# A change to a kernel

A Trainium2 kernel in raw Bass. Each change is traced through the code before it is run; then its result is given, and at the end why.

## The inputs

From the reference program:

~~~python
kernel_name = 'mk_lm_tower_d1_tok_ids1024_r4_e9320c'
~~~

The reference program's inputs, by name, type and shape:

~~~text
x: int32 [8, 1024]
L0_tok_embed: float32 [65536, 64]
L0_tok_proj_w: float32 [256, 64]
L0_tok_scale: float32 []
L0_attn_Wq_down: float32 [256, 1024]
L0_attn_Wk_down: float32 [256, 1024]
L0_attn_Wv_down: float32 [256, 1024]
L0_attn_Wq_up_c: float32 [64, 8]
L0_attn_Wq_up_e: float32 [64, 8]
L0_attn_Wk_up_c: float32 [64, 8]
L0_attn_Wk_up_e: float32 [64, 8]
L0_attn_Wv_up: float32 [64, 16]
L0_attn_Wc: float32 [256, 256]
L0_ffn_gate_w: float32 [8, 256]
L0_ffn_we_gate: float32 [8, 256, 256]
L0_ffn_we_up: float32 [8, 256, 256]
L0_ffn_we_down: float32 [8, 256, 256]
L0_ffn_ws_gate: float32 [512, 256]
L0_ffn_ws_up: float32 [512, 256]
L0_ffn_ws_down: float32 [256, 512]
~~~

## The kernel

This version passes the check below. Parts that the changes do not touch are left out, as marked.

~~~python
from contextlib import ExitStack
import numpy as np
import concourse.bass as bass
from concourse import mybir
ALU = mybir.AluOpType
ACT = mybir.ActivationFunctionType
AX = mybir.AxisListType
F32 = mybir.dt.float32
BF16 = mybir.dt.bfloat16
I32 = mybir.dt.int32
U32 = mybir.dt.uint32
P = 128
BANK = 512
B, T, C = 8, 1024, 256
N = B * T
DIM = 64
H, DH, HALF = 16, 16, 8
LAT = 64
KT = C // P
TILES = T // P
# ... lines 21 to 24 left out
UH = 4
UB = H // UH
UNITS = B * UB
PARTS = 3
AUG = 6 * DH
VW = DH + 1
E, EI, TOPK = 8, 256, 2
CAP = 2560
# ... lines 33 to 35 left out
FILL = E * CAP // UNITS
MASKED = -1e30
assert CAP == -(-5 * N * TOPK // (4 * E))
class Steps:
    def __init__(self, sem, names, free=1):
        self.sem, self.free, self.per = sem, free, len(names)
        self.at = {name: n + 1 for n, name in enumerate(names)}
        assert len(self.at) == self.per
    def by(self, name, run=0):
        return run * self.per + (self.at[name] + self.free)
    def before(self, run):
        return run * self.per + self.free
    def end(self, run=0):
        return run * self.per + (self.per + self.free)
class Moves:
    def __init__(self, sem, per=1, free=1):
        self.sem, self.per, self.free = sem, per, free
    def by(self, run, n=None):
        return run * (16 * self.per) + 16 * (self.free + (self.per if n is None else n))
    def before(self, run):
        return self.by(run, 0)
def prepare(nc, io, keep):
    with ExitStack() as ctx:
        sb = lambda name, shape, dt=F32: ctx.enter_context(nc.sbuf_tensor(name, shape, dt))
        sem = lambda name: ctx.enter_context(nc.semaphore(name))
# ... lines 61 to 66 left out
        identf = sb("identf_p", [P, P])
        down_t = sb("down_t", [P, 3, H // 2, C])
        up = sb("up", [P, 3, 2, 3 * HALF])
        ps = ctx.enter_context(nc.psum_tensor("ps_prepare", [P, 8, BANK], F32))
# ... lines 71 to 144 left out
        def _(pe):
# ... lines 146 to 160 left out
STEPS = [(c, j) for c in range(2) for j in range(4 * (c + 1))]
NS = len(STEPS)
# ... lines 163 to 167 left out
def alone(eng, sem, value, waited):
    eng.wait_ge(sem, value)
    if not isinstance(value, int):
        eng.sem_inc(waited, 1)
def at_first(x):
    return isinstance(x, int) and x == 0
def towers(nc, io, keep):
    with ExitStack() as ctx:
        sb = lambda name, shape, dt=F32: ctx.enter_context(nc.sbuf_tensor(name, shape, dt))
        sem = lambda name: ctx.enter_context(nc.semaphore(name))
        st = ctx.enter_context(nc.psum_tensor("st", [P, 4, BANK], F32))
        sm = ctx.enter_context(nc.psum_tensor("sm", [P, 3, BANK], F32))
        pv = ctx.enter_context(nc.psum_tensor("pv", [P, BANK], F32))
        identf, maskf = sb("identf", [P, P]), sb("maskf", [P, P])
        identb, maskb = sb("identb", [P, P], BF16), sb("maskb", [P, P], BF16)
        proj, scale = sb("proj", [P, C]), sb("scale", [P, 1])
# ... lines 184 to 195 stand in the diff
        embT = small[:, 0:T]
# ... lines 197 to 204 stand in the diff
        prob = sb("prob", [P, 4, 2, BANK])
        mx = sb("mx", [P, UH, len(MAX_BLOCKS)])
        nmax = sb("nmax", [P, UH, TILES])
        m_parts, m_res = sb("m_parts", [UH * TILES, PARTS, P], BF16), sb("m_res", [UH * TILES, P])
# ... lines 209 to 225 stand in the diff
        parts_stored = [Moves(sem("q_parts_stored"), 4), Moves(sem("k_parts_stored"), 4)]
        v_moved = Steps(sem("v_moved"), ["0", "1"])
        aug_loaded = [Moves(sem(f"aug{q}_loaded"), 9) for q in range(UB)]
        m_pe = Steps(sem("max_pe"), [f"m{k}" for k in range(MAXES)] + ["t"])
        m_dve = Steps(sem("max_dve"), [f"m{k}" for k in range(MAXES)] + ["cp", "mn", "hi", "res", "mid", "lo"])
        m_stored, m_loaded = Moves(sem("m_stored")), Moves(sem("m_loaded"))
        zeroed = Moves(sem("queues_zeroed"), UNITS)
        a_st = Steps(sem("scores"), [f"{n}" for n in range(2 * NS)])
        a_exp = Steps(sem("exps"), [f"{n}" for n in range(2 * NS)], free=2)
        a_mask = Steps(sem("masked"), [f"{2 * s + p}" for s in DIAG for p in range(2)])
        a_pv = Steps(sem("summed"), [f"{s}" for s in range(NS)], free=2)
        a_out = Steps(sem("sums_kept"), ["0", "1"])
        b_pe = Steps(sem("back_pe"), [f"yt{t}" for t in range(TILES)] + [f"z{n}" for n in range(4)]
                     + [f"w{k}" for k in range(4)] + [f"p{n}" for n in range(4)] + ["gate"])
        b_act = Steps(sem("back_act"), ["z0", "z2", "ln", "rs", "p0", "p2"])
        b_dve = Steps(sem("back_dve"), [f"{a}{t}" for t in range(TILES) for a in ("rc", "y")] + ["z1", "z3"]
# ... lines 242 to 265 stand in the diff
                             (scale[:], io["scale"]), (w_out[:], io["w_out"].rearrange("(k p) c -> p k c", p=P)),
# ... lines 267 to 283 stand in the diff
                            parts[:, side, y_]).then_inc(parts_stored[side].sem, 16)
            def load_aug(b, q):
                for side in range(2):
                    alone(sp, parts_stored[side].sem, parts_stored[side].by(b), waited_sp)
                heads = slice(UH * q, UH * (q + 1))
# ... lines 289 to 300 left out
            def maxima():
# ... lines 302 to 304 left out
            def attend(u, b, q, left):
                alone(sp, a_st.sem, a_st.before(u), waited_sp)
                if left >= 3:
# ... lines 308 to 366 stand in the diff
                readers = ("rc", "t1", "t2")
                for s in range(4):
                    c, side = divmod(s, 2)
# ... lines 370 to 391 left out
                    pe.wait_ge(m_dve.sem, m_dve.by("res", u - 1))
# ... lines 393 to 401 left out
            def maxima():
# ... lines 403 to 408 left out
            def attend(u, b, q, left):
                pe.wait_ge(m_loaded.sem, m_loaded.by(u))
                if q == 0:
# ... lines 412 to 419 stand in the diff
                    n = 2 * s + p
                    pe.wait_ge(a_exp.sem, a_exp.by(str(n), u) - 2)
                    for x in range(2):
                        hh = 2 * p + x
                        ins = pe.matmul(st[:, hh, off:BANK], ka[0:AUG + PARTS, q, hh, P * j:P * (j + 1)],
# ... lines 425 to 444 left out
                for s in range(NS):
                    blocks = [k for k in range(MAX_PER * s, MAX_PER * (s + 1)) if left >= 2]
                    for p in range(2):
# ... lines 448 to 450 left out
                        for k in blocks[p:p + 1]:
                            max_block(u + 2, (q + 2) % UB, k)
                    if s:
                        sums(s - 1)
# ... lines 455 to 461 stand in the diff
                    if t >= 4:
                        pe.wait_ge(b_dve.sem, b_dve.by(f"y{t - 4}", b))
                    for g in range(4):
                        ins = pe.transpose(st[:, t % 4, P * g:P * (g + 1)], yT_raw[:, g, P * t:P * (t + 1)], identf[:])
                    ins.then_inc(b_pe.sem, 1)
                for n in range(4):
                    half, ct = divmod(n, 2)
                    pe.wait_ge(b_dve.sem, b_dve.by(f"y{4 + n if n < 2 else 7}", b))
                    for q in range(4):
                        ins = pe.transpose(st[:, n, P * q:P * (q + 1)], y[:, 4 * half + q, P * ct:P * (ct + 1)], identf[:])
                    ins.then_inc(b_pe.sem, 1)
                pe.wait_ge(b_act.sem, b_act.by("z2", b))
                pe.wait_ge(b_dve.sem, b_dve.by("z3", b))
                for k in range(4):
                    for q in range(2):
                        t = 2 * k + q
                        for ct in range(KT):
# ... lines 479 to 524 stand in the diff
                for s in range(4):
                    c, side = divmod(s, 2)
# ... lines 527 to 568 stand in the diff
                nc.gpsimd.tensor_copy(row_of[:], keep["index"][:, bass.ds(b * TILES, TILES)]).then_inc(row_of_ready.sem, 1)
            def gather(b, tiles):
                alone(pool, row_of_ready.sem, row_of_ready.end(b), waited_pool)
                for t in tiles:
                    nc.gpsimd.indirect_dma_start(
# ... lines 574 to 597 stand in the diff
                for s in range(NS):
                    c, j = STEPS[s]
                    if s in DIAG:
                        off = P * j - BANK * c
                        for p in range(2):
                            n = 2 * s + p
                            alone(pool, a_exp.sem, a_exp.by(str(n), u), waited_pool)
                            at = prob[:, n % 4, :, off:off + P]
# ... lines 606 to 639 stand in the diff
                dve.wait_ge(steps.sem, steps.by("n1", run))
                tt(tmp[:], tmp[:], var[:], ALU.mult).then_inc(steps.sem, 1)
                dve.wait_ge(steps.sem, steps.by("n2", run))
                ts(tmp[:], tmp[:], -0.5, 1.5, ALU.mult, ALU.add).then_inc(steps.sem, 1)
# ... lines 644 to 655 stand in the diff
                for s in range(4):
# ... lines 657 to 677 stand in the diff
            def move_v(b):
                dve.wait_ge(f_act.sem, f_act.end(b))
                out = v[:, :, 0:H * VW].rearrange("p t (h d) -> p t h d", d=VW)
                for k in range(2):
                    tiles = slice(4 * k, 4 * k + 4)
# ... lines 683 to 699 left out
                dve.wait_ge(m_dve.sem, m_dve.by("res", u))
# ... lines 701 to 703 left out
            def maxima():
# ... lines 705 to 708 left out
                        max_end(0)
            def attend(u, b, q, left):
# ... lines 711 to 722 stand in the diff
                    blocks = [k for k in range(MAX_PER * s, MAX_PER * (s + 1)) if left >= 2]
                    for k in blocks[:2]:
# ... lines 725 to 734 stand in the diff
                    if t >= 2:
                        dve.wait_ge(b_dve.sem, b_dve.by(f"y{t - 2}", b))
                    nc.vector.reciprocal(rden[:, t % 2, :], src[:, :, DH]).then_inc(b_dve.sem, 1)
# ... lines 738 to 743 stand in the diff
                    nc.vector.tensor_copy(yT[:, ct, BANK * half:BANK * (half + 1)], st[:, n, :]).then_inc(b_dve.sem, 1)
                dve.wait_ge(h_loaded.sem, h_loaded.by(b))
                for k in range(4):
# ... lines 747 to 767 stand in the diff
        sb = lambda name, shape, dt=F32: ctx.enter_context(nc.sbuf_tensor(name, shape, dt))
        sem = lambda name: ctx.enter_context(nc.semaphore(name))
# ... lines 770 to 777 left out
        before, ones = sb("r_before", [P, P]), sb("r_ones", [P, P])
        ps = ctx.enter_context(nc.psum_tensor("ps_route", [P, 2, BANK], F32))
# ... lines 780 to 785 left out
        def _(sp):
# ... lines 787 to 791 left out
        def _(act):
# ... lines 793 to 795 left out
        def _(pe):
# ... lines 797 to 801 left out
        def _(dve):
            ts, tt, red = nc.vector.tensor_scalar, nc.vector.tensor_tensor, nc.vector.tensor_reduce
            steps = [0]
# ... lines 805 to 855 left out
            link(nc.vector.tensor_copy(keep["gather"][:], slot[:]))
# ... lines 857 to 873 left out
        sb = lambda name, shape, dt=F32: ctx.enter_context(nc.sbuf_tensor(name, shape, dt))
        sem = lambda name: ctx.enter_context(nc.semaphore(name))
# ... lines 876 to 878 left out
        identf = sb("identf_e", [P, P])
# ... lines 880 to 900 left out
        const_loaded = sem("const_e_loaded")
        waited_sp, waited_pool = sem("waited_sp_e"), sem("waited_pool_e")
# ... lines 903 to 924 left out
        def in_order(eng, first_half, expert_run, second_half):
            with eng.Fori(0, RUNS) as i:
                first_half(i)
            with eng.Fori(0, E // 2 - 1) as r:
                expert_run(r, False)
            expert_run(E // 2 - 1, True)
            with eng.Fori(0, RUNS - 1) as i:
                second_half(i, False)
            second_half(RUNS - 1, True)
# ... lines 934 to 946 left out
                sp.dma_start(xs[:, x], keep["x2T"].rearrange("p k (n t) -> n p k t", t=CH)[2 * run + x]).then_inc(xs_loaded[x].sem, 16)
            def load_hs(run, x):
                sp.dma_start(hs[:, x], chunk_of(keep["h2"])[2 * run + x]).then_inc(hs_loaded[x].sem, 16)
# ... lines 950 to 966 left out
                sp.dma_start(row[:, t % SRING], tiles_of(keep["x2"])[i * RS + t]).then_inc(row_loaded[t % SRING].sem, 16)
# ... lines 968 to 976 left out
                sp.dma_start(xg[:, x % 2], queue_of(keep["queue"])[r * ITEMS + x]).then_inc(xg_loaded[x % 2].sem, 16)
# ... lines 978 to 1046 left out
            def gather(i, tiles):
                nc.gpsimd.tensor_copy(idx[:, 0:tiles], keep["gather"][:, bass.ds(i * RG, tiles), :]).then_inc(idx_ready.sem, 1)
                alone(pool, idx_ready.sem, idx_ready.by("copied", i + RUNS), waited_pool)
                for t in range(tiles):
                    k = t % RING
                    alone(pool, combined.sem, combined.by(f"{t}", i) - RING, waited_pool)
                    for n in range(TOPK):
                        nc.gpsimd.indirect_dma_start(
                            out=g_row[:, k, n], out_offset=None, in_=keep["expert_out"],
                            in_offset=bass.IndirectOffsetOnAxis(ap=idx[:, t, n:n + 1], axis=0),
                        ).then_inc(gathered[k].sem, 16)
                for k in range(RING):
                    if k < tiles:
                        n = len(range(k, tiles, RING))
                        alone(pool, gathered[k].sem, gathered[k].by(i, TOPK * n), waited_pool)
# ... lines 1062 to 1237 left out
        sb = lambda name, shape, dt=F32: ctx.enter_context(nc.sbuf_tensor(name, shape, dt))
        keep = {
            "h": dram("h_rows", [N, C]), "h2": dram("h2_rows", [N, C]),
            "x2": dram("x2_rows", [N, C]), "x2T": dram("x2_cols", [P, KT, N]),
            "parts": dram("qk_parts", [B, 2, PARTS, 2, P, T], BF16),
            "max": dram("max_parts", [UNITS, PARTS, UH * TILES, P], BF16),
            "logits": dram("logits", [B, P, TILES, E]), "queue": dram("queues", [E * CAP, C]),
# ... lines 1245 to 1259 left out
    cols = lambda a: np.ascontiguousarray(np.repeat(a.T, H, axis=0).astype(f))
# ... lines 1261 to 1271 left out
    before = np.concatenate([flat[:1], flat[:-1]])
    t = lambda x, *axes: np.ascontiguousarray(np.transpose(np.asarray(x), axes or None))
    side = lambda *x: np.ascontiguousarray(np.concatenate([np.asarray(v) for v in x], axis=1))
# ... lines 1275 to 1296 left out
~~~

## The check

Each version is built for the chip and then run in the instruction-level simulator with its race detector on. The run must end, and the outputs must be finite and agree with the reference within bounds. A version can fail by a data race, a semaphore race, a deadlock, NaN or inf, wrong values, a read of memory that it has not written, or a refusal by the build. The simulator fills memory that was never written with NaN and refuses most reads of bytes that still belong to an earlier tile.

## Change 1, to the kernel above

~~~diff
--- before.py
+++ after.py
@@ -184,12 +184,12 @@
         w_out, w_gate = sb("w_out", [P, KT, C]), sb("w_gate", [P, KT, E])
         cos, sin = sb("cos", [P, T]), sb("sin", [P, T])
         emb = sb("emb", [P, TILES, P])
+        hx = sb("hx", [P, TILES, C])
         h = sb("h", [P, TILES, C])
         x2 = sb("x2", [P, TILES, C])
         stats, mv = sb("stats", [P, TILES, 6]), sb("mv", [P, TILES, 2])
         var, lnv, rstd, tmp = (sb(n, [P, TILES]) for n in ("var", "lnv", "rstd", "tmp"))
         big = sb("big", [P, 4, T])
-        xn = big[:, 0:2].rearrange("p a t -> p (a t)").rearrange("p (t c) -> p t c", c=C)
         xnT = big[:, 2:4]
         yT_raw = big
         small = sb("small", [P, TILES * C])
@@ -197,8 +197,8 @@
         y = small[:].rearrange("p (t c) -> p t c", c=C)
         yT = sb("yT", [P, KT, T])
         parts = sb("parts", [P, 2, 2, PARTS, BANK], BF16)
-        res = sb("res", [P, 2, BANK])
-        rot_a, rot_b, rot_c = sb("rot_a", [P, BANK]), sb("rot_b", [P, BANK]), sb("rot_c", [P, BANK])
+        res = sb("res", [P, 2, 2, BANK])
+        rot, rot_b = sb("rot", [P, BANK]), sb("rot_b", [P, BANK])
         v_next = sb("v_next", [P, TILES, H, DH])
         v = sb("v", [P, TILES, H * VW + DH])
         qa, ka = sb("qa", [P, UB, UH, T], BF16), sb("ka", [P, UB, UH, T], BF16)
@@ -209,17 +209,18 @@
         rden = sb("rden", [P, 2, H])
         lg_sb = sb("lg_sb", [P, TILES, E])
         row_of = sb("row_of", [P, TILES], U32)
-        zero = sb("zero", [P, FILL // P, C])
+        zero = sb("zero", [P, C])
+        ones = sb("ones", [PARTS, P], BF16)
         qk = [f"{a}{s}" for s in range(4) for a in ("c", "e", "r")]
         f_pe = Steps(sem("front_pe"), ["et0", "et1", "h0", "h1", "h2", "h3", "x0", "x1", "x2", "x3"] + qk
                      + [f"v{k}" for k in range(4)])
         f_act = Steps(sem("front_act"), ["et0", "et1", "h0", "h1", "h2", "h3", "ln", "rs", "x0", "x2"]
-                      + [f"{a}{s}" for s in range(4) for a in ("hc", "he")] + [f"v{k}" for k in range(4)])
+                      + [f"{a}{s}" for s in range(4) for a in ("hc", "mc", "he", "me")] + [f"v{k}" for k in range(4)])
         norm_steps = [f"st{t}" for t in range(TILES)] + [f"ag{t}" for t in range(TILES)] + ["var", "n1", "n2", "n3", "n4"] \
             + [f"xn{t}" for t in range(TILES)]
         f_dve = Steps(sem("front_dve"), norm_steps + ["x1", "x3"]
                       + [f"{a}{s}" for s in range(4) for a in ("rc", "t1", "t2", "qe", "re")])
-        f_pool = Steps(sem("front_pool"), [f"{a}{s}" for s in range(4) for a in ("mc", "lc", "me", "le")])
+        f_pool = Steps(sem("front_pool"), [f"{a}{s}" for s in range(4) for a in ("lc", "le")])
         emb_loaded = Moves(sem("emb_loaded"), TILES, free=0)
         row_of_ready = Steps(sem("row_of_ready"), ["copied"])
         h_stored = Moves(sem("h_stored"))
@@ -242,24 +243,38 @@
                       + [f"a{k}" for k in range(4)] + norm_steps + ["p1", "p3", "gate"])
         h_loaded, h2_stored, x2_stored, x2T_stored, lg_stored = (Moves(sem(n)) for n in (
             "h_loaded", "h2_stored", "x2_stored", "x2T_stored", "lg_stored"))
-        const_loaded, const_made = sem("const_loaded"), sem("const_made")
+        const_loaded, const_made, ones_loaded = sem("const_loaded"), sem("const_made"), sem("ones_loaded")
         waited_sp, waited_pool, waited_dve, waited_pe = (sem(f"waited_{n}") for n in ("sp", "pool", "dve", "pe"))
         block = ctx.enter_context(nc.Block())
-        def in_order(eng, front, maxima, attend, back1, back2):
-            front(0)
+        def norm_beside(b, q, left):
+            if q < 2 and not at_first(b):
+                return b_dve, b_act, b - 1, h, x2
+            if q >= 2 and left >= UB + UB - q:
+                return f_dve, f_act, b + 2, hx, hx
+            return None
+        def in_order(eng, front1, norm, front2, maxima, attend, between, back):
+            front1(0)
+            norm(f_dve, f_act, 0, hx, hx)
+            front2(0)
             maxima()
-            front(1)
+            front1(1)
+            norm(f_dve, f_act, 1, hx, hx)
+            front2(1)
             def batch(b, left):
                 for q in range(UB):
                     attend(UB * b + q, b, q, UB - 1 - q + UB * left)
-                back1(b, left > 0)
+                    if q == 1:
+                        between(b - 1, None if at_first(b) else b - 1, b + 2 if left > 1 else None)
+                back(b, left > 0)
                 if left > 1:
-                    front(b + 2)
-                back2(b, left > 1)
-            with eng.Fori(0, B - 2) as b:
+                    front2(b + 2)
+            batch(0, 2)
+            with eng.Fori(1, B - 2) as b:
                 batch(b, 2)
             batch(B - 2, 1)
             batch(B - 1, 0)
+            norm(b_dve, b_act, B - 1, h, x2)
+            between(B - 1, B - 1, None)
         @block.sync
         def _(sp):
             for dst, src in ((identf[:], io["identity"]), (maskf[:], io["mask"]), (proj[0:DIM, :], io["proj_t"]),
@@ -267,17 +282,23 @@
                              (w_gate[:], io["gate_t"].rearrange("(k p) e -> p k e", p=P)),
                              (cos[:], io["cos"]), (sin[:], io["sin"])):
                 sp.dma_start(dst, src).then_inc(const_loaded, 16)
-            sp.wait_ge(const_made, 4)
+            sp.wait_ge(const_made, 3)
             for m in (h_stored, *parts_stored, *aug_loaded, m_stored, m_loaded, zeroed,
                       h_loaded, h2_stored, x2_stored, x2T_stored, lg_stored):
                 sp.sem_inc(m.sem, 16)
-            def front(b):
+            sp.wait_ge(const_made, 10)
+            for q in range(UB):
+                sp.dma_start(ka[AUG:AUG + PARTS, q].rearrange("r h (n t) -> r (h n) t", t=P),
+                             ones[:].unsqueeze(1).to_broadcast([PARTS, UH * TILES, P])).then_inc(ones_loaded, 16)
+            rows = lambda name, b: keep[name].rearrange("(b t p) c -> b p t c", p=P, t=TILES)[b]
+            def front1(b):
                 alone(sp, f_act.sem, f_act.by("h3", b), waited_sp)
-                sp.dma_start(keep["h"].rearrange("(b t p) c -> b p t c", p=P, t=TILES)[b], h[:]).then_inc(h_stored.sem, 16)
+                sp.dma_start(rows("h", b), hx[:]).then_inc(h_stored.sem, 16)
+            def front2(b):
                 for s in range(4):
                     c, side = divmod(s, 2)
                     alone(sp, f_pool.sem, f_pool.by(f"le{s}", b), waited_sp)
-                    alone(sp, f_act.sem, f_act.by(f"he{s}", b), waited_sp)
+                    alone(sp, f_act.sem, f_act.by(f"me{s}", b), waited_sp)
                     for y_ in range(2):
                         sp.dma_start(
                             keep["parts"][b, side, :, y_, :, BANK * c:BANK * (c + 1)].rearrange("p r t -> r p t"),
@@ -308,59 +329,74 @@
                     load_aug(b + (q + 3) // UB, (q + 3) % UB)
                 if left:
                     move_max(u + 1, (q + 1) % UB)
-                if q == 0:
-                    if left >= UB:
-                        alone(sp, f_dve.sem, f_dve.by("xn7", b + 1), waited_sp)
-                        alone(sp, h_stored.sem, h_stored.by(b + 1), waited_sp)
-                    else:
+                if q == 2:
+                    alone(sp, h_stored.sem, h_stored.by(b), waited_sp)
+                    if not at_first(b):
                         alone(sp, b_dve.sem, b_dve.by("xn7", b - 1), waited_sp)
                         alone(sp, h2_stored.sem, h2_stored.by(b - 1), waited_sp)
-                    sp.dma_start(h[:], keep["h"].rearrange("(b t p) c -> b p t c", p=P, t=TILES)[b]).then_inc(h_loaded.sem, 16)
-                sp.dma_start(keep["queue"].rearrange("(n p r) c -> n p r c", p=P, r=FILL // P)[u], zero[:]).then_inc(zeroed.sem, 16)
-            def back1(b, more):
+                    sp.dma_start(h[:], rows("h", b)).then_inc(h_loaded.sem, 16)
+                sp.dma_start(keep["queue"].rearrange("(n p r) c -> n p r c", p=P, r=FILL // P)[u],
+                             zero[:].unsqueeze(1).to_broadcast([P, FILL // P, C])).then_inc(zeroed.sem, 16)
+            def between(_, old, new):
+                if old is not None:
+                    alone(sp, b_dve.sem, b_dve.by("xn7", old), waited_sp)
+                    sp.dma_start(rows("x2", old), x2[:]).then_inc(x2_stored.sem, 16)
+                if new is not None:
+                    front1(new)
+                if old is not None:
+                    alone(sp, b_act.sem, b_act.by("p2", old), waited_sp)
+                    alone(sp, b_dve.sem, b_dve.by("p3", old), waited_sp)
+                    sp.dma_start(keep["x2T"].rearrange("p k (b t) -> b p k t", t=T)[old], yT[:]).then_inc(x2T_stored.sem, 16)
+                    alone(sp, b_dve.sem, b_dve.by("gate", old), waited_sp)
+                    sp.dma_start(keep["logits"][old], lg_sb[:]).then_inc(lg_stored.sem, 16)
+            def back(b, more):
                 alone(sp, b_dve.sem, b_dve.by("a3", b), waited_sp)
-                sp.dma_start(keep["h2"].rearrange("(b t p) c -> b p t c", p=P, t=TILES)[b], h[:]).then_inc(h2_stored.sem, 16)
-                alone(sp, b_dve.sem, b_dve.by("xn7", b), waited_sp)
-                sp.dma_start(keep["x2"].rearrange("(b t p) c -> b p t c", p=P, t=TILES)[b], x2[:]).then_inc(x2_stored.sem, 16)
-            def back2(b, ahead):
-                alone(sp, b_act.sem, b_act.by("p2", b), waited_sp)
-                alone(sp, b_dve.sem, b_dve.by("p3", b), waited_sp)
-                sp.dma_start(keep["x2T"].rearrange("p k (b t) -> b p k t", t=T)[b], xnT).then_inc(x2T_stored.sem, 16)
-                alone(sp, b_dve.sem, b_dve.by("gate", b), waited_sp)
-                sp.dma_start(keep["logits"][b], lg_sb[:]).then_inc(lg_stored.sem, 16)
-            in_order(sp, front, maxima, attend, back1, back2)
+                sp.dma_start(rows("h2", b), h[:]).then_inc(h2_stored.sem, 16)
+            nothing = lambda *_: None
+            in_order(sp, front1, nothing, front2, maxima, attend, between, back)
             for m in (h_stored, h2_stored, x2_stored, x2T_stored, lg_stored):
                 alone(sp, m.sem, m.by(B - 1), waited_sp)
             alone(sp, zeroed.sem, zeroed.by(0), waited_sp)
         @block.tensor
         def _(pe):
             pe.wait_ge(const_loaded, 16 * 8)
-            pe.wait_ge(const_made, 9)
+            pe.wait_ge(const_made, 11)
             for steps in (f_pe, m_pe, a_st, a_pv, b_pe):
                 pe.sem_inc(steps.sem, steps.free)
-            def front(b):
+            def embed_turn(b):
                 pe.wait_ge(emb_loaded.sem, emb_loaded.by(b))
-                if isinstance(b, int) and b == 1:
-                    pe.wait_ge(f_act.sem, f_act.end(0))
-                elif not at_first(b):
-                    pe.wait_ge(b_dve.sem, b_dve.by("a3", b - 2))
                 for half in range(2):
-                    for q in range(4):
-                        ins = pe.transpose(st[:, half, P * q:P * (q + 1)], emb[:, 4 * half + q, :], identf[:])
+                    for x in range(4):
+                        ins = pe.transpose(st[:, half, P * x:P * (x + 1)], emb[:, 4 * half + x, :], identf[:])
                     ins.then_inc(f_pe.sem, 1)
+            def embed(b, old):
                 for k, bank in enumerate((2, 3, 0, 1)):
                     pe.wait_ge(f_act.sem, f_act.by("et0" if k < 2 else "et1", b))
-                    for q in range(2):
-                        t = 2 * k + q
-                        ins = pe.matmul(st[:, bank, C * q:C * (q + 1)], embT[:, P * t:P * (t + 1)], proj[:],
+                    if old is not None:
+                        pe.wait_ge(*((b_dve.sem, b_dve.by(f"p{bank_turn[k]}", old)) if bank_turn[k] % 2 else
+                                     (b_act.sem, b_act.by(f"p{bank_turn[k]}", old))))
+                    for x in range(2):
+                        t = 2 * k + x
+                        ins = pe.matmul(st[:, bank, C * x:C * (x + 1)], embT[:, P * t:P * (t + 1)], proj[:],
                                         start=True, stop=True)
                     ins.then_inc(f_pe.sem, 1)
+            bank_turn = (0, 1, 2, 3)
+            def front1(b):
+                if b:
+                    pe.wait_ge(f_act.sem, f_act.end(b - 1))
+                embed_turn(b)
+                embed(b, None)
+            def front2(b):
+                if isinstance(b, int) and b < 2:
+                    pe.wait_ge(f_act.sem, f_act.by("h3", b))
+                else:
+                    pe.wait_ge(b_dve.sem, b_dve.by("a3", b - 2))
                 for ct in range(KT):
                     for half in range(2):
-                        for q in range(4):
-                            t = 4 * half + q
+                        for x in range(4):
+                            t = 4 * half + x
                             pe.wait_ge(f_dve.sem, f_dve.by(f"xn{t}", b))
-                            ins = pe.transpose(st[:, 2 * ct + half, P * q:P * (q + 1)], xn[:, t, P * ct:P * (ct + 1)], identf[:])
+                            ins = pe.transpose(st[:, 2 * ct + half, P * x:P * (x + 1)], hx[:, t, P * ct:P * (ct + 1)], identf[:])
                         ins.then_inc(f_pe.sem, 1)
                 pe.wait_ge(f_act.sem, f_act.by("x2", b))
                 pe.wait_ge(f_dve.sem, f_dve.by("x3", b))
@@ -412,8 +448,16 @@
                     pe.wait_ge(v_moved.sem, v_moved.end(b))
                     if left >= UB:
                         pe.wait_ge(f_act.sem, f_act.end(b + 1))
+                    else:
+                        pe.wait_ge(b_dve.sem, b_dve.by("a3", b - 1))
+                if at_first(u):
+                    pe.wait_ge(ones_loaded, 16 * UB)
+                if q == 2:
+                    if left >= UB + 2:
+                        pe.wait_ge(f_act.sem, f_act.by("h3", b + 2))
                     if not at_first(b):
-                        pe.wait_ge(b_dve.sem, b_dve.before(b))
+                        pe.wait_ge(b_act.sem, b_act.end(b - 1))
+                        pe.wait_ge(b_dve.sem, b_dve.end(b - 1))
                 def scores(s, p):
                     c, j = STEPS[s]
                     off = max(0, P * j - BANK * c)
@@ -455,7 +499,7 @@
                     for k in blocks[2:]:
                         max_block(u + 2, (q + 2) % UB, k)
                 sums(NS - 1)
-            def back1(b, more):
+            def back(b, more):
                 pe.wait_ge(a_out.sem, a_out.before(UB * b + UB))
                 pe.wait_ge(a_exp.sem, a_exp.before(UB * b + UB))
                 for t in range(TILES):
@@ -479,46 +523,54 @@
                             ins = pe.matmul(st[:, k, C * q:C * (q + 1)], yT[:, ct, P * t:P * (t + 1)], w_out[:, ct],
                                             start=(ct == 0), stop=(ct == KT - 1))
                     ins.then_inc(b_pe.sem, 1)
-            def back2(b, ahead):
-                if ahead:
-                    pe.wait_ge(f_act.sem, f_act.end(b + 2))
-                pe.wait_ge(b_dve.sem, b_dve.by("xn7", b))
-                for n in range(4):
-                    half, ct = divmod(n, 2)
-                    for q in range(4):
-                        ins = pe.transpose(st[:, n, P * q:P * (q + 1)], x2[:, 4 * half + q, P * ct:P * (ct + 1)], identf[:])
+            def between(b, old, new):
+                if isinstance(b, int) and b == B - 1:
+                    pe.wait_ge(b_dve.sem, b_dve.by("a3", b))
+                else:
+                    pe.wait_ge(a_exp.sem, a_exp.before(UB * b + UB + 2))
+                if new is not None:
+                    embed_turn(new)
+                if old is not None:
+                    pe.wait_ge(b_dve.sem, b_dve.by("xn7", old))
+                    for n, bank in enumerate((2, 3, 0, 1)):
+                        half, ct = divmod(n, 2)
+                        if new is not None and n >= 2:
+                            pe.wait_ge(f_act.sem, f_act.by(f"et{bank}", new))
+                        for x in range(4):
+                            ins = pe.transpose(st[:, bank, P * x:P * (x + 1)], x2[:, 4 * half + x, P * ct:P * (ct + 1)], identf[:])
+                        ins.then_inc(b_pe.sem, 1)
+                if new is not None:
+                    embed(new, old)
+                if old is not None:
+                    if new is not None:
+                        pe.wait_ge(f_act.sem, f_act.by("h0", new))
+                    pe.wait_ge(b_act.sem, b_act.by("p2", old))
+                    pe.wait_ge(b_dve.sem, b_dve.by("p3", old))
+                    for t in range(TILES):
+                        for ct in range(KT):
+                            ins = pe.matmul(st[:, 2, E * t:E * (t + 1)], yT[:, ct, P * t:P * (t + 1)], w_gate[:, ct],
+                                            start=(ct == 0), stop=(ct == KT - 1))
                     ins.then_inc(b_pe.sem, 1)
-                pe.wait_ge(b_act.sem, b_act.by("p2", b))
-                pe.wait_ge(b_dve.sem, b_dve.by("p3", b))
-                for t in range(TILES):
-                    for ct in range(KT):
-                        ins = pe.matmul(st[:, 0, E * t:E * (t + 1)], xnT[:, ct, P * t:P * (t + 1)], w_gate[:, ct],
-                                        start=(ct == 0), stop=(ct == KT - 1))
-                ins.then_inc(b_pe.sem, 1)
-            in_order(pe, front, maxima, attend, back1, back2)
+            in_order(pe, front1, lambda *_: None, front2, maxima, attend, between, back)
         @block.scalar
         def _(act):
             a = nc.scalar.activation
             act.wait_ge(const_loaded, 16 * 8)
             for steps in (f_act, a_exp, b_act):
                 act.sem_inc(steps.sem, steps.free)
-            def front(b):
+            def embed_turn(b):
                 for k in range(2):
                     act.wait_ge(f_pe.sem, f_pe.by(f"et{k}", b))
-                    if k == 0 and not (isinstance(b, int) and b < 2):
-                        act.wait_ge(b_pe.sem, b_pe.by("z3", b - 2))
                     a(embT[:, BANK * k:BANK * (k + 1)], st[:, k, :], ACT.Copy).then_inc(f_act.sem, 1)
-                if isinstance(b, int) and b == 1:
-                    act.wait_ge(f_dve.sem, f_dve.by("xn7", 0))
-                    act.wait_ge(h_stored.sem, h_stored.by(0))
-                elif not at_first(b):
-                    act.wait_ge(b_dve.sem, b_dve.by("xn7", b - 2))
-                    act.wait_ge(h2_stored.sem, h2_stored.by(b - 2))
+            def embed(b):
                 for k, bank in enumerate((2, 3, 0, 1)):
                     act.wait_ge(f_pe.sem, f_pe.by(f"h{k}", b))
-                    a(h[:, 2 * k:2 * k + 2, :].rearrange("p t c -> p (t c)"), st[:, bank, :], ACT.Identity,
+                    a(hx[:, 2 * k:2 * k + 2, :].rearrange("p t c -> p (t c)"), st[:, bank, :], ACT.Identity,
                       scale=scale[:, 0:1]).then_inc(f_act.sem, 1)
-                rsqrt(f_dve, f_act, b)
+            def front1(b):
+                embed_turn(b)
+                embed(b)
+            def front2(b):
                 for k in (0, 2):
                     act.wait_ge(f_pe.sem, f_pe.by(f"x{k}", b))
                     a(xnT[:, k // 2, 0:BANK], st[:, k, :], ACT.Copy).then_inc(f_act.sem, 1)
@@ -527,42 +579,54 @@
                     act.wait_ge(parts_stored[side].sem, parts_stored[side].by(b, 2 * (s // 2)))
                     act.wait_ge(f_pe.sem, f_pe.by(f"c{s}", b))
                     a(parts[:, side, 0, 0, :], st[:, 3 * s % 4, :], ACT.Copy).then_inc(f_act.sem, 1)
+                    act.wait_ge(f_dve.sem, f_dve.by(f"rc{s}", b))
+                    a(parts[:, side, 0, 1, :], res[:, s % 2, 0, :], ACT.Copy).then_inc(f_act.sem, 1)
                     act.wait_ge(f_dve.sem, f_dve.by(f"qe{s}", b))
-                    a(parts[:, side, 1, 0, :], rot_c[:], ACT.Copy).then_inc(f_act.sem, 1)
+                    a(parts[:, side, 1, 0, :], rot[:], ACT.Copy).then_inc(f_act.sem, 1)
+                    act.wait_ge(f_dve.sem, f_dve.by(f"re{s}", b))
+                    a(parts[:, side, 1, 1, :], res[:, s % 2, 1, :], ACT.Copy).then_inc(f_act.sem, 1)
                 act.wait_ge(v_moved.sem, v_moved.before(b))
                 for k in range(4):
                     act.wait_ge(f_pe.sem, f_pe.by(f"v{k}", b))
                     a(v_next[:, 2 * k:2 * k + 2].rearrange("p t h d -> p (t h d)"), st[:, k, :], ACT.Copy).then_inc(f_act.sem, 1)
-            def rsqrt(dve_steps, act_steps, b):
+            def rsqrt(dve_steps, act_steps, b, *_):
                 act.wait_ge(dve_steps.sem, dve_steps.by("var", b))
                 a(lnv[:], var[:], ACT.Ln).then_inc(act_steps.sem, 1)
                 act.wait_ge(act_steps.sem, act_steps.by("ln", b))
                 a(rstd[:], lnv[:], ACT.Exp, scale=-0.5).then_inc(act_steps.sem, 1)
             def attend(u, b, q, left):
+                norm = norm_beside(b, q, left)
                 for s, (c, j) in enumerate(STEPS):
+                    if norm and q % 2 == 0 and s == NS - 1:
+                        rsqrt(*norm)
                     off = max(0, P * j - BANK * c)
                     act.wait_ge(a_pv.sem, a_pv.by(str(s), u) - 2)
                     for p in range(2):
                         n = 2 * s + p
                         act.wait_ge(a_st.sem, a_st.by(str(n), u))
                         a(prob[:, n % 4, :, off:BANK], st[:, 2 * p:2 * p + 2, off:BANK], ACT.Exp).then_inc(a_exp.sem, 1)
-            def back1(b, more):
+            def between(_, old, new):
+                if new is not None:
+                    embed_turn(new)
+                if old is not None:
+                    for n, bank in ((0, 2), (2, 0)):
+                        half, ct = divmod(n, 2)
+                        act.wait_ge(b_pe.sem, b_pe.by(f"p{n}", old))
+                        a(yT[:, ct, BANK * half:BANK * (half + 1)], st[:, bank, :], ACT.Copy).then_inc(b_act.sem, 1)
+                if new is not None:
+                    embed(new)
+            def back(b, more):
+                act.wait_ge(x2T_stored.sem, x2T_stored.before(b))
                 for n in (0, 2):
                     half, ct = divmod(n, 2)
                     act.wait_ge(b_pe.sem, b_pe.by(f"z{n}", b))
                     a(yT[:, ct, BANK * half:BANK * (half + 1)], st[:, n, :], ACT.Copy).then_inc(b_act.sem, 1)
-                rsqrt(b_dve, b_act, b)
-            def back2(b, ahead):
-                for n in (0, 2):
-                    half, ct = divmod(n, 2)
-                    act.wait_ge(b_pe.sem, b_pe.by(f"p{n}", b))
-                    a(xnT[:, ct, BANK * half:BANK * (half + 1)], st[:, n, :], ACT.Copy).then_inc(b_act.sem, 1)
-            in_order(act, front, lambda: None, attend, back1, back2)
+            in_order(act, front1, rsqrt, front2, lambda: None, attend, between, back)
         @block.gpsimd
         def _(pool):
             for steps in (f_pool, a_mask, row_of_ready):
                 pool.sem_inc(steps.sem, steps.free)
-            pool.wait_ge(const_made, 4)
+            pool.wait_ge(const_made, 1)
             def rows_of(b):
                 if not at_first(b):
                     alone(pool, emb_loaded.sem, emb_loaded.before(b), waited_pool)
@@ -574,24 +638,23 @@
                         out=emb[:, t, 0:DIM], out_offset=None, in_=io["embed"],
                         in_offset=bass.IndirectOffsetOnAxis(ap=row_of[:, t:t + 1], axis=0),
                     ).then_inc(emb_loaded.sem, 16)
-            def front(b):
-                if isinstance(b, int):
-                    rows_of(b)
-                    if b:
-                        alone(pool, f_pe.sem, f_pe.by("et1", b - 1), waited_pool)
-                    gather(b, range(TILES))
+            def front1(b):
+                rows_of(b)
+                if b:
+                    alone(pool, f_pe.sem, f_pe.by("et1", b - 1), waited_pool)
+                gather(b, range(TILES))
+            def front2(b):
                 for s in range(4):
                     c, side = divmod(s, 2)
                     stored = parts_stored[side]
                     alone(pool, stored.sem, stored.by(b, 2 * (s // 2)), waited_pool)
-                    for y_, (r, m_, l_) in enumerate((("rc", "mc", "lc"), ("re", "me", "le"))):
+                    for y_, (r, m_) in enumerate((("rc", "mc"), ("re", "me"))):
                         alone(pool, f_dve.sem, f_dve.by(f"{r}{s}", b), waited_pool)
-                        nc.gpsimd.tensor_copy(parts[:, side, y_, 1, :], res[:, y_, :]).then_inc(f_pool.sem, 1)
-                        alone(pool, f_pool.sem, f_pool.by(f"{m_}{s}", b), waited_pool)
-                        nc.gpsimd.tensor_tensor(parts[:, side, y_, 2, :], res[:, y_, :], parts[:, side, y_, 1, :],
+                        alone(pool, f_act.sem, f_act.by(f"{m_}{s}", b), waited_pool)
+                        nc.gpsimd.tensor_tensor(parts[:, side, y_, 2, :], res[:, s % 2, y_, :], parts[:, side, y_, 1, :],
                                                 ALU.subtract).then_inc(f_pool.sem, 1)
             def attend(u, b, q, left):
-                ahead = left >= UB + UB - q
+                ahead = q < 2 and left >= UB + UB - q
                 if ahead and q == 0:
                     alone(pool, f_pe.sem, f_pe.by("et1", b + 1), waited_pool)
                     rows_of(b + 2)
@@ -606,34 +669,35 @@
                             nc.gpsimd.affine_select(out=at, in_=at, compare_op=ALU.is_ge, fill=0.0, base=0,
                                                     pattern=[[0, 2], [1, P]], channel_multiplier=-1).then_inc(a_mask.sem, 1)
                     elif ahead and s == PLAIN[0]:
-                        gather(b + 2, (2 * q, 2 * q + 1))
+                        gather(b + 2, range(4 * q, 4 * q + 4))
             nothing = lambda *_: None
-            in_order(pool, front, nothing, attend, nothing, nothing)
+            in_order(pool, front1, nothing, front2, nothing, attend, nothing, nothing)
         @block.vector
         def _(dve):
             ts, tt = nc.vector.tensor_scalar, nc.vector.tensor_tensor
             nc.vector.memset(emb[:], 0.0).then_inc(const_made, 1)
-            nc.vector.memset(ka[96:96 + PARTS, :], 1.0).then_inc(const_made, 1)
             nc.vector.memset(v[:], 1.0).then_inc(const_made, 1)
             nc.vector.memset(zero[:], 0.0).then_inc(const_made, 1)
-            dve.wait_ge(const_made, 4)
+            dve.wait_ge(const_made, 3)
             nc.vector.memset(proj[64:P, :], 0.0).then_inc(const_made, 1)
             for steps in (f_dve, m_dve, a_out, b_dve, v_moved):
                 dve.sem_inc(steps.sem, steps.free)
             dve.wait_ge(const_loaded, 16 * 8)
             nc.vector.tensor_copy(identb[:], identf[:]).then_inc(const_made, 1)
             nc.vector.tensor_copy(maskb[:], maskf[:]).then_inc(const_made, 1)
-            dve.sem_inc(const_made, 2)
-            dve.wait_ge(const_made, 9)
-            def norm(steps, run, out):
-                for t in range(TILES):
-                    nc.vector.bn_stats(stats[:, t, :], h[:, t, :]).then_inc(steps.sem, 1)
+            nc.vector.memset(ones[:], 1.0).then_inc(const_made, 1)
+            dve.sem_inc(const_made, 4)
+            dve.wait_ge(const_made, 11)
+            def norm_stats(steps, run, src, tiles):
+                for t in tiles:
+                    nc.vector.bn_stats(stats[:, t, :], src[:, t, :]).then_inc(steps.sem, 1)
+            def norm_var(steps, run):
                 for t in range(TILES):
                     alone(dve, steps.sem, steps.by(f"st{t}", run), waited_dve)
                     nc.vector.bn_aggr(mv[:, t, :], stats[:, t, :]).then_inc(steps.sem, 1)
                 dve.wait_ge(steps.sem, steps.by("ag7", run))
                 ts(var[:], mv[:, :, 1], EPS, None, ALU.add).then_inc(steps.sem, 1)
-                act_steps = f_act if steps is f_dve else b_act
+            def norm_root(steps, act_steps, run):
                 dve.wait_ge(act_steps.sem, act_steps.by("rs", run))
                 dve.wait_ge(steps.sem, steps.by("var", run))
                 tt(tmp[:], rstd[:], rstd[:], ALU.mult).then_inc(steps.sem, 1)
@@ -644,12 +708,30 @@
                 dve.wait_ge(steps.sem, steps.by("n3", run))
                 tt(rstd[:], rstd[:], tmp[:], ALU.mult).then_inc(steps.sem, 1)
                 dve.wait_ge(steps.sem, steps.by("n4", run))
-                for t in range(TILES):
-                    ts(out[:, t, :], h[:, t, :], mv[:, t, 0:1], rstd[:, t:t + 1], ALU.subtract, ALU.mult).then_inc(steps.sem, 1)
+            def norm_place(steps, run):
+                if steps is f_dve:
+                    dve.wait_ge(h_stored.sem, h_stored.by(run))
+                else:
+                    dve.wait_ge(x2_stored.sem, x2_stored.before(run))
+            def norm_apply(steps, run, src, out, tiles):
+                for t in tiles:
+                    ts(out[:, t, :], src[:, t, :], mv[:, t, 0:1], rstd[:, t:t + 1], ALU.subtract, ALU.mult).then_inc(steps.sem, 1)
+            def norm_done(steps, run):
                 dve.wait_ge(steps.sem, steps.by(f"xn{TILES - 1}", run))
-            def front(b):
-                dve.wait_ge(f_act.sem, f_act.by("h3", b))
-                norm(f_dve, b, xn)
+            def norm_input(steps, run):
+                if steps is f_dve:
+                    dve.wait_ge(f_act.sem, f_act.by("h3", run))
+                else:
+                    dve.wait_ge(b_dve.sem, b_dve.by("a3", run))
+            def norm(steps, act_steps, run, src, out):
+                norm_input(steps, run)
+                norm_stats(steps, run, src, range(TILES))
+                norm_var(steps, run)
+                norm_root(steps, act_steps, run)
+                norm_place(steps, run)
+                norm_apply(steps, run, src, out, range(TILES))
+                norm_done(steps, run)
+            def front2(b):
                 for k in (1, 3):
                     dve.wait_ge(f_pe.sem, f_pe.by(f"x{k}", b))
                     nc.vector.tensor_copy(xnT[:, k // 2, BANK:], st[:, k, :]).then_inc(f_dve.sem, 1)
@@ -657,21 +739,18 @@
                     c, side = divmod(s, 2)
                     cols = slice(BANK * c, BANK * (c + 1))
                     bank = [(3 * s + k) % 4 for k in range(3)]
-                    if s:
-                        dve.wait_ge(f_pool.sem, f_pool.by(f"le{s - 1}", b))
-                    else:
-                        dve.wait_ge(f_pool.sem, f_pool.before(b))
+                    dve.wait_ge(f_pool.sem, f_pool.by(f"le{s - 2}", b) if s >= 2 else f_pool.before(b))
                     dve.wait_ge(f_act.sem, f_act.by(f"hc{s}", b))
-                    tt(res[:, 0, :], st[:, bank[0], :], parts[:, side, 0, 0, :], ALU.subtract).then_inc(f_dve.sem, 1)
+                    tt(res[:, s % 2, 0, :], st[:, bank[0], :], parts[:, side, 0, 0, :], ALU.subtract).then_inc(f_dve.sem, 1)
                     dve.wait_ge(f_pe.sem, f_pe.by(f"e{s}", b))
-                    tt(rot_a[:], st[:, bank[1], :], cos[:, cols], ALU.mult).then_inc(f_dve.sem, 1)
+                    tt(rot[:], st[:, bank[1], :], cos[:, cols], ALU.mult).then_inc(f_dve.sem, 1)
                     dve.wait_ge(f_pe.sem, f_pe.by(f"r{s}", b))
                     tt(rot_b[:], st[:, bank[2], :], sin[:, cols], ALU.mult).then_inc(f_dve.sem, 1)
                     dve.wait_ge(f_dve.sem, f_dve.by(f"t2{s}", b))
-                    tt(rot_c[:], rot_a[:], rot_b[:], ALU.add).then_inc(f_dve.sem, 1)
+                    tt(rot[:], rot[:], rot_b[:], ALU.add).then_inc(f_dve.sem, 1)
                     dve.wait_ge(f_dve.sem, f_dve.by(f"qe{s}", b))
                     dve.wait_ge(f_act.sem, f_act.by(f"he{s}", b))
-                    tt(res[:, 1, :], rot_c[:], parts[:, side, 1, 0, :], ALU.subtract).then_inc(f_dve.sem, 1)
+                    tt(res[:, s % 2, 1, :], rot[:], parts[:, side, 1, 0, :], ALU.subtract).then_inc(f_dve.sem, 1)
                     dve.wait_ge(f_dve.sem, f_dve.by(f"re{s}", b))
                 if at_first(b):
                     move_v(0)
@@ -711,12 +790,33 @@
                 def sums_out(c):
                     s = max(s_ for s_, c_ in LAST_OF.items() if c_ == c)
                     if q == c == 0:
-                        dve.wait_ge(x2T_stored.sem, x2T_stored.before(b))
                         if left >= UB:
                             dve.wait_ge(f_pe.sem, f_pe.end(b + 1))
-                        dve.wait_ge(b_pe.sem, b_pe.before(b))
+                        else:
+                            dve.wait_ge(b_pe.sem, b_pe.by("yt7", b - 1))
                     dve.wait_ge(a_pv.sem, a_pv.by(str(s), u))
                     nc.vector.tensor_copy(yT_raw[:, q, BANK * c:BANK * (c + 1)], pv[:]).then_inc(a_out.sem, 1)
+                beside = norm_beside(b, q, left)
+                def norm_step(s):
+                    if not beside:
+                        return
+                    steps, act_steps, run, src, out = beside
+                    if q % 2 == 0:
+                        if s == 0:
+                            norm_input(steps, run)
+                        if s < TILES:
+                            norm_stats(steps, run, src, [s])
+                        if s == TILES:
+                            norm_var(steps, run)
+                    else:
+                        if s == 0:
+                            norm_root(steps, act_steps, run)
+                        if s == 2:
+                            norm_place(steps, run)
+                        if 2 <= s < TILES + 2:
+                            norm_apply(steps, run, src, out, [s - 2])
+                        if s == TILES + 2:
+                            norm_done(steps, run)
                 if left:
                     max_end(u + 1)
                 for s in range(NS):
@@ -725,10 +825,11 @@
                         max_block(u + 2, k)
                     if s - 1 in LAST_OF:
                         sums_out(LAST_OF[s - 1])
+                    norm_step(s)
                     for k in blocks[2:]:
                         max_block(u + 2, k)
                 sums_out(1)
-            def back1(b, more):
+            def back(b, more):
                 for t in range(TILES):
                     dve.wait_ge(b_pe.sem, b_pe.by(f"yt{t}", b))
                     src = st[:, t % 4, :].rearrange("p (h d) -> p h d", d=32)
@@ -738,6 +839,7 @@
                     dve.wait_ge(b_dve.sem, b_dve.by(f"rc{t}", b))
                     tt(y[:, t, :].rearrange("p (h d) -> p h d", d=DH), src[:, :, 0:DH],
                        rden[:, t % 2, :].unsqueeze(2).to_broadcast([P, H, DH]), ALU.mult).then_inc(b_dve.sem, 1)
+                dve.wait_ge(x2T_stored.sem, x2T_stored.before(b))
                 for n in (1, 3):
                     half, ct = divmod(n, 2)
                     dve.wait_ge(b_pe.sem, b_pe.by(f"z{n}", b))
@@ -747,21 +849,20 @@
                     dve.wait_ge(b_pe.sem, b_pe.by(f"w{k}", b))
                     at = h[:, 2 * k:2 * k + 2, :].rearrange("p t c -> p (t c)")
                     tt(at, st[:, k, :], at, ALU.add).then_inc(b_dve.sem, 1)
-                dve.wait_ge(b_dve.sem, b_dve.by("a3", b))
-                dve.wait_ge(x2_stored.sem, x2_stored.before(b))
-                norm(b_dve, b, x2)
                 if more:
                     dve.wait_ge(a_pv.sem, a_pv.before(UB * b + UB))
                     move_v(b + 1)
-            def back2(b, ahead):
-                for n in (1, 3):
+            def between(_, old, new):
+                if old is None:
+                    return
+                for n, bank in ((1, 3), (3, 1)):
                     half, ct = divmod(n, 2)
-                    dve.wait_ge(b_pe.sem, b_pe.by(f"p{n}", b))
-                    nc.vector.tensor_copy(xnT[:, ct, BANK * half:BANK * (half + 1)], st[:, n, :]).then_inc(b_dve.sem, 1)
-                dve.wait_ge(b_pe.sem, b_pe.by("gate", b))
-                dve.wait_ge(lg_stored.sem, lg_stored.before(b))
-                nc.vector.tensor_copy(lg_sb[:].rearrange("p t e -> p (t e)"), st[:, 0, 0:TILES * E]).then_inc(b_dve.sem, 1)
-            in_order(dve, front, maxima, attend, back1, back2)
+                    dve.wait_ge(b_pe.sem, b_pe.by(f"p{n}", old))
+                    nc.vector.tensor_copy(yT[:, ct, BANK * half:BANK * (half + 1)], st[:, bank, :]).then_inc(b_dve.sem, 1)
+                dve.wait_ge(b_pe.sem, b_pe.by("gate", old))
+                dve.wait_ge(lg_stored.sem, lg_stored.before(old))
+                nc.vector.tensor_copy(lg_sb[:].rearrange("p t e -> p (t e)"), st[:, 2, 0:TILES * E]).then_inc(b_dve.sem, 1)
+            in_order(dve, lambda b: None, norm, front2, maxima, attend, between, back)
 def route(nc, io, keep):
     shape = [P, ALLT, E]
     with ExitStack() as ctx:
~~~

### Trace

1. Hunks, in order.
- 184: new `hx` (8 KiB per partition); view `xn` removed.
- 197: `res` doubled; `rot_a/b/c` become `rot`, `rot_b`.
- 209: `zero` shrinks to [P, C]; new `ones` [3, 128] bf16; `mc`/`me` move from `f_pool` to `f_act`.
- 242: `ones_loaded`, `norm_beside`, new `in_order`; batch 0 peeled, `Fori(1, B - 2)`.
- 267: SP waits `const_made` 3 and 10; four broadcast DMAs `ones` to `ka`; `hx` stored as "h".
- 308: SP `h` load at q == 2; broadcast `zero`; `between`/`back`; PE front split, `bank_turn`.
- 412: PE attend waits.
- 455, 479: PE `between` on banks 2,3,0,1; gate into bank 2; ACT front loses waits.
- 527: ACT mid copies, `rsqrt` inside attend, `between`; Pool waits `const_made` 1.
- 574, 606: Pool gathers at q < 2; DVE constants recounted; norm split.
- 644 to 747: `norm_place`, `res[:, s % 2]`, in-place `rot`, `norm_step`, DVE `between`.

2. Space. Per partition: `hx` +8192, `res` +4096, rot −2048, `ones` +256. `zero` was FILL/P = 640/128 = 5 rows × 1024 = 5120 and is now 1024, so −4096. Net +6400 bytes. `qa` and `ka` take 32 KiB each, `prob` and `big` 16 each, the twelve-odd tensors of 4 to 9 KiB about 85, the rest about 17. That is near 195 KiB before the change, and with the net it stays under the roughly 208 usable that the Trainium skill page "SBUF — State Buffer" gives.

3. `const_made` counts. Memsets of `emb`, `v`, `zero` give 1, 2, 3; SP's wait of 3 and Pool's wait of 1 (`emb`) match. After `dve.wait_ge(const_made, 3)`: `proj` gives 4, `identb` 5, `maskb` 6, `ones` 7 in completion order, and `dve.sem_inc(const_made, 4)` adds 4. Total 11, which PE and DVE wait for. That count agrees.

4. Does `sp.wait_ge(const_made, 10)` imply that `ones` is written? The increments after 3 are four engine +1s and one sequencer +4. The Trainium skill page "PSUM — Partial Sum Buffer" states that a sequencer-only instruction waits only for earlier instructions to be dispatched, not completed, so an increment there is no completion signal. No wait stands between `nc.vector.memset(ones[:], 1.0).then_inc(const_made, 1)` and `dve.sem_inc(const_made, 4)`.
- Order A: 4, 5, 6, 7 (`ones` done), 11. The value 10 is skipped, and the wait is met by the +4.
- Order B: 4, 5, then +4 gives 9, `maskb` gives 10, `ones` gives 11. The wait is met by `maskb`, with `ones` still in flight.
- Order C: 6, then +4 gives 10, `ones` pending.
Different increments meet this wait, and in B and C SP issues the four DMAs that read `ones[:]` with the memset unfinished. The old code waited only at 4 (before any sequencer increment could issue) and at 9 (the full total); both were unambiguous. 10 is one below the new total. This is a semaphore fault at start-up, with an unordered read of `ones` behind it.

5. Legality of the new operands. The broadcast sits on the DMA source, in a middle dim, with dim 0 still the partition; the destination names each element once. `ones` and `ka` are both bf16, so there is no cast on SP. `ka[AUG:AUG + PARTS]` is rows 96 to 98, the rows of the removed memset; 4 × 16 = `16 * UB` matches PE's wait at u = 0. ACT copying `res` into bf16 `parts` is an SBUF to SBUF activation. Whether the builder accepts a zero step on an SBUF DMA source is not visible in the printed lines.

6. `hx`. Trip 0: ACT writes h0..h3, SP stores after "h3", DVE normalises in place after `norm_place` waits `h_stored.by(0)`. ACT's `embed(1)` overwrites `hx` after `f_pe` h0 of run 1; PE's `front1(1)` waits `f_act.end(0)`, which follows the x transposes. For new = 2: `embed(2)` in `between` follows PE's attend(0), long after `front2(1)`. Norm of b+2 runs at q = 2, 3 when left ≥ 8 − q: with batch left 2, q=2 gives 9 ≥ 6; with left 1, 5 ≥ 6 fails, as it should. Closed by `norm_place`.

7. Step order per semaphore. `f_act`: et, h (between), ln/rs (q=2, s=11), x0.. (front2). `b_act`: z0, z2 (back), ln/rs (next batch q=0), p0, p2 (between). `b_dve`: a3, norm at q=0,1, p1, p3, gate. `b_pe`: w then p, gate. All follow the name lists. NS = 4+8 = 12, so s reaches `TILES + 2` = 10 and `norm_done` runs.

8. Banks in `between`. PE waits `a_exp.before(4b+6)`; with b−1 passed in, that is unit 4b+2, the end of q=1's exps. `embed_turn` writes banks 0,1; p0,p1 go to 2,3; p2,p3 to 0,1 after et0, et1. `embed` k writes bank (2,3,0,1)[k] after p_k is copied. The gate writes bank 2 after "h0". q=2 scores wait `f_act` h3, `b_act.end`, `b_dve.end`. ACT order et0, et1, p0, p2, h0..h3 forms no cycle with PE. The final `between(7,7,None)` waits "a3".

9. `small` (embT aliasing `y`). The removed wait on z3 of b−2 is covered: et(new) follows PE's `embed_turn`, while z3 of the previous batch was consumed before w matmuls. `y` writes in back(b) follow `b_pe` yt, whose chain passes `f_act` h3 at q=2.

10. `h` and `yT`. The load at q=2 waits `h_stored.by(b)`, "xn7" of b−1 and `h2_stored.by(b−1)`. `yT` in `between` is written after p_n, which follows xn7, hence a3, hence the w matmuls. back(b) waits `x2T_stored.before(b)` on ACT and DVE, and z follows y steps that follow the gate read. `x2` is guarded by `x2_stored.before(run)`.

11. `res`, `rot`. DVE overwrites `res[:, s % 2]` after `le{s-2}`, which itself waited `me{s-2}` on ACT. `rot` is rewritten at t1 of s+1 after `he{s}` and `re{s}` were waited. Shared `rstd`/`var`/`mv`: the two norms alternate, each ending in `norm_done`; ACT's `ln` waits "var" of the same run. Pool's four gathers per q total 8, after et1 of b+1.

12. Weighing. Steps 6 to 11 close on printed waits, and space fits. The fault of step 4 is met first, before any batch: a wait at 10 that either the sequencer's +4 or `maskb`'s +1 can meet. The forecast is a semaphore race; a data race report on `ones` against the DMA read is the second possibility. A pass needs the detector to treat the +4 as ordered after the memset.

Verdict before the run: it fails with a semaphore race (chance of passing: 22 in 100).

### Result

The version failed with a data race.

~~~text
RaceCondition: Single-core race (core 0)
READ(ones) without proper synchronization with prior op WRITE(ones) which is DVE instruction #92, but this READ is only synchronized with DVE instructions through #91. The current op is SDMA packets on HWDGE queue of SP (qSPDynamicHW) engines 0,1,2 (#19 on engine 0).
Prior Instruction I-9829 : DVE Memset out=[dt.bfloat16@ones_set:[[128, 3], [1, 128]]] mode=Const constant=16256  update:S[const_made]++1
Current Instruction I-367 :  SP DMACopy wait:S[const_made]>=10 out=[dt.bfloat16@ka_set+1572864:[[16384, 3], [128, 32], [1, 128]]] in=[dt.bfloat16@ones_set:[[128, 3], [0, 32], [1, 128]]] queue=qSPDynamicHW mode=Copy oob_is_err=True cce_op=AluOpType.bypass single_packet=False ant_dge_precooked=False  update:S[ones_loaded]+=16
~~~

## Trying a fix

Step 4 of the trace found this fault. Its Orders B and C are the message's case: SP's `const_made>=10` passes synchronized only through DVE #91, while #92, the bf16 `ones` memset, is outstanding. The repair makes SP wait for the full total, 11.

~~~diff
--- before.py
+++ after.py
@@ -287,5 +287,5 @@
                       h_loaded, h2_stored, x2_stored, x2T_stored, lg_stored):
                 sp.sem_inc(m.sem, 16)
-            sp.wait_ge(const_made, 10)
+            sp.wait_ge(const_made, 11)
             for q in range(UB):
                 sp.dma_start(ka[AUG:AUG + PARTS, q].rearrange("r h (n t) -> r (h n) t", t=P),
~~~

Three memsets, then four more DVE increments and the `sem_inc` of 4 total 11, so no order can meet the wait before `ones` is written. DVE and PE already wait for 11, and DVE needs nothing from the `ones` DMAs to supply it, so no cycle arises. Space is unchanged. The main risk is a second fault in the reordered batches that the start-up race hid; the trace's steps 6 to 11 found their printed waits sufficient. Chance of passing: 80 in 100.

The patched version passed the check.

The run confirms that waiting for the full total cures the race: the four DMAs start after the `ones` memset, and the batches behind them pass the simulator (not run on a chip). It does not decide between Orders B and C. The patch keeps the whole change and gives up only issue of those DMAs while `ones` is pending. The other printed waits on `const_made`, at 1, 3 and 11, need no mending.

## Why change 1 failed

By its count alone, a wait on a semaphore fed by both one engine's completions and a `sem_inc` guarantees only the completions left after the `sem_inc` amount is subtracted. Completions that the engine waited for before the `sem_inc` are guaranteed too once its amount is needed to meet the wait. The rule rests on the point in step 4 that a sequencer increment signals no completion. Before the change, the wait at 4 was held by `dve.wait_ge(const_made, 4)` and the wait at 9 was the full total, which covered the `ka` memset.

On a chip the read is equally unordered and could put stale bytes into rows 96 to 98 of `ka`. The window is one small memset, so DMA latency may hide it (not run).

The trace in hindsight. Step 4 found the cause, and its counts hold: orders B and C leave `ones` pending at 10. It went wrong in its last sentence, "a semaphore fault at start-up, with an unordered read of `ones` behind it". Step 12 then ranked "a semaphore race" above "a data race report on `ones`".

The assumption was that the checker objects to the wait itself because two increments can meet it. The message raises no such objection: it reports the read. The printed code pointed there: the four DMAs reading `ones[:]` stand directly behind the wait, and 10 − 4 = 6 engine increments exclude the seventh. That is a concrete unordered write and read of one buffer.

The open question of step 5 is settled: the zero-step source was built, as `[0, 32]` in I-367 shows. The trace named no second fault, and the patched version met none. In step 2 the net of +6400 bytes recounts, but the breakdown does not: `parts` takes 12 KiB, outside "4 to 9 KiB", and the listed shares (64, 32, about 85 and about 17) add to about 198 KiB, not "near 195". The version was built, so the conclusion that it fits stands.

To carry over. When a `sem_inc` and one engine's completions feed one semaphore and a new wait lies below the total, look first for a wait or an explicit drain in front of the `sem_inc` that holds it until the needed write is complete. Where there is neither, subtract the `sem_inc` amount from the threshold to see which writes its count alone guarantees. If the `sem_inc` amount is needed to meet the wait and a read behind the wait needs a later write, as here, expect the report to be a data race on that buffer.
